# A change to a kernel

A Trainium2 kernel in raw Bass. Each change is traced through the code before it is run; then its result is given, and at the end why.

## The reference

~~~python
import numpy as np
import jax
import jax.numpy as jnp
def _softmax(x, axis=-1):
    return jax.nn.softmax(x, axis=axis)
def _gelu(x):
    return jax.nn.gelu(x, approximate=True)
def _silu(x):
    return jax.nn.silu(x)
def _sigmoid(x):
    return jax.nn.sigmoid(x)
def _layernorm(x, axis=-1, eps=1e-05):
    m = jnp.mean(x, axis=axis, keepdims=True)
    v = jnp.var(x, axis=axis, keepdims=True)
    return (x - m) / jnp.sqrt(v + eps)
def _scatter_add(tgt, idx, src, axis=0):
    return tgt.at[idx].add(src)
def _segment_sum(src, seg, n):
    return jax.ops.segment_sum(src, seg, n)
kernel_name = 'mk_macaron_d1_jaxref_r8_ea3c8a'
def setup_inputs(seed: int=0):
    np.random.seed(seed)
    _w = jnp.asarray
    def _L0_attn_setup():
        import jax, jax.numpy as jnp
        import numpy as np
        B, S, D_MODEL = (2, 256, 128)
        NUM_HEADS, ATTN_DIM = (16, 64)
        key = jax.random.key(seed)
        ks = jax.random.split(key, 9)
        scale = 1.0 / np.sqrt(D_MODEL)
        states = jax.random.normal(ks[0], (B, S, D_MODEL), dtype=jnp.float32)
        Wq = jax.random.normal(ks[1], (D_MODEL, NUM_HEADS * ATTN_DIM), dtype=jnp.float32) * scale
        bq = jnp.zeros((NUM_HEADS * ATTN_DIM,), dtype=jnp.float32)
        Wk = jax.random.normal(ks[2], (D_MODEL, NUM_HEADS * ATTN_DIM), dtype=jnp.float32) * scale
        bk = jnp.zeros((NUM_HEADS * ATTN_DIM,), dtype=jnp.float32)
        Wv = jax.random.normal(ks[3], (D_MODEL, NUM_HEADS * ATTN_DIM), dtype=jnp.float32) * scale
        bv = jnp.zeros((NUM_HEADS * ATTN_DIM,), dtype=jnp.float32)
        Wo = jax.random.normal(ks[4], (NUM_HEADS * ATTN_DIM, D_MODEL), dtype=jnp.float32) * scale
        bo = jnp.zeros((D_MODEL,), dtype=jnp.float32)
        return {'states': states, 'Wq': Wq, 'bq': bq, 'Wk': Wk, 'bk': bk, 'Wv': Wv, 'bv': bv, 'Wo': Wo, 'bo': bo}
    _L0_attn_in = _L0_attn_setup()
    def _L0_ffn_setup():
        import jax, jax.numpy as jnp
        import numpy as np
        B, S, D = (4, 256, 128)
        E = 8
        DFF = 512
        CAP_FACTOR = 1.25
        key = jax.random.key(seed)
        ks = jax.random.split(key, 4)
        std_gate = float(np.sqrt(0.1 / D))
        inputs = jax.random.normal(ks[0], (B, S, D), dtype=jnp.float32)
        gate_w = jax.random.normal(ks[1], (E, D), dtype=jnp.float32) * std_gate
        w1 = jax.random.normal(ks[2], (E, D, DFF), dtype=jnp.float32) * (1.0 / np.sqrt(D))
        b1 = jnp.zeros((E, DFF), dtype=jnp.float32)
        w2 = jax.random.normal(ks[3], (E, DFF, D), dtype=jnp.float32) * (1.0 / np.sqrt(DFF))
        b2 = jnp.zeros((E, D), dtype=jnp.float32)
        return {'inputs': inputs, 'gate_w': gate_w, 'w1': w1, 'b1': b1, 'w2': w2, 'b2': b2}
    _L0_ffn_in = _L0_ffn_setup()
    _d = {'L0_attn_states': _L0_attn_in['states'], 'L0_attn_Wq': _L0_attn_in['Wq'], 'L0_attn_bq': _L0_attn_in['bq'], 'L0_attn_Wk': _L0_attn_in['Wk'], 'L0_attn_bk': _L0_attn_in['bk'], 'L0_attn_Wv': _L0_attn_in['Wv'], 'L0_attn_bv': _L0_attn_in['bv'], 'L0_attn_Wo': _L0_attn_in['Wo'], 'L0_attn_bo': _L0_attn_in['bo'], 'L0_ffn_gate_w': _L0_ffn_in['gate_w'], 'L0_ffn_w1': _L0_ffn_in['w1'], 'L0_ffn_b1': _L0_ffn_in['b1'], 'L0_ffn_w2': _L0_ffn_in['w2'], 'L0_ffn_b2': _L0_ffn_in['b2']}
    _x0 = _d['L0_attn_states']
    _d['L0_attn_states'] = jax.random.normal(jax.random.fold_in(jax.random.key(seed), 1), (4, 512, 128), dtype=_x0.dtype)
    del _x0
    return _d
def reference(L0_attn_states, L0_attn_Wq, L0_attn_bq, L0_attn_Wk, L0_attn_bk, L0_attn_Wv, L0_attn_bv, L0_attn_Wo, L0_attn_bo, L0_ffn_gate_w, L0_ffn_w1, L0_ffn_b1, L0_ffn_w2, L0_ffn_b2):
    def _L0_attn_ref(states, Wq, bq, Wk, bk, Wv, bv, Wo, bo):
        import jax, jax.numpy as jnp
        import numpy as np
        B, S, D_MODEL = (2, 256, 128)
        NUM_HEADS, ATTN_DIM = (16, 64)
        b, s, _ = states.shape
        h, d = (NUM_HEADS, ATTN_DIM)
        def proj(W, bias):
            y = jnp.tanh(states @ W + bias)
            return y.reshape(b, s, h, d).transpose(0, 2, 1, 3)
        q, k, v = (proj(Wq, bq), proj(Wk, bk), proj(Wv, bv))
        alpha = jnp.einsum('bhqd,bhkd->bhqk', q, k) / jnp.sqrt(jnp.float32(d))
        causal = jnp.tril(jnp.ones((s, s), dtype=bool))
        alpha = jnp.where(causal, alpha, jnp.finfo(jnp.float32).min)
        alpha = jax.nn.softmax(alpha, axis=-1)
        ctx = jnp.einsum('bhqk,bhkd->bhqd', alpha, v)
        ctx = ctx.transpose(0, 2, 1, 3).reshape(b, s, h * d)
        return jnp.tanh(ctx @ Wo + bo)
    def _L0_ffn_ref(inputs, gate_w, w1, b1, w2, b2):
        import jax, jax.numpy as jnp
        import numpy as np
        B, S, D = (4, 256, 128)
        E = 8
        DFF = 512
        CAP_FACTOR = 1.25
        d_model = inputs.shape[-1]
        tokens = inputs.reshape(-1, d_model)
        T = tokens.shape[0]
        num_experts = gate_w.shape[0]
        capacity = int(np.ceil(CAP_FACTOR * T / num_experts))
        logits = jnp.einsum('td,ed->te', tokens.astype(jnp.float32), gate_w)
        probs = jax.nn.softmax(logits, axis=-1)
        expert_idx = jnp.argmax(probs, axis=-1)
        mask = jax.nn.one_hot(expert_idx, num_experts, dtype=jnp.float32)
        ranks = jnp.cumsum(mask, axis=0) - 1.0
        keep = (ranks < capacity) * mask
        pos = ranks.astype(jnp.int32)
        sec_mask = jax.nn.one_hot(pos, capacity, dtype=jnp.float32) * keep[:, :, None]
        combine_weights = probs[:, :, None] * sec_mask
        dispatch = jnp.einsum('tec,td->ecd', sec_mask, tokens)
        h = jax.nn.relu(jnp.einsum('ecd,edh->ech', dispatch, w1) + b1[:, None, :])
        expert_out = jnp.einsum('ech,ehd->ecd', h, w2) + b2[:, None, :]
        ans = jnp.einsum('tec,ecd->td', combine_weights, expert_out)
        return ans.reshape(inputs.shape)
    x = L0_attn_states
    x = x + 0.5 * _L0_ffn_ref(_layernorm(x, axis=-1), L0_ffn_gate_w, L0_ffn_w1, L0_ffn_b1, L0_ffn_w2, L0_ffn_b2)
    x = x + _L0_attn_ref(_layernorm(x, axis=-1), L0_attn_Wq, L0_attn_bq, L0_attn_Wk, L0_attn_bk, L0_attn_Wv, L0_attn_bv, L0_attn_Wo, L0_attn_bo)
    x = x + 0.5 * _L0_ffn_ref(_layernorm(x, axis=-1), L0_ffn_gate_w, L0_ffn_w1, L0_ffn_b1, L0_ffn_w2, L0_ffn_b2)
    return x
_drawn_inputs = setup_inputs
def setup_inputs(seed=0):
    import zlib
    import numpy as np
    out = dict(_drawn_inputs(seed))
    spreads = {'L0_attn_bq': (0.0, 0.685),
     'L0_attn_bk': (0.0, 0.8),
     'L0_attn_bv': (0.0, 0.1),
     'L0_attn_bo': (0.0, 0.1),
     'L0_ffn_b1': (0.0, 0.509),
     'L0_ffn_b2': (0.0, 0.385)}
    factors = {}
    for name, (base, spread) in spreads.items():
        noise = np.random.default_rng([zlib.crc32(name.encode()), seed]).standard_normal(out[name].shape)
        drawn = base * np.exp(spread * noise) if base else spread * noise
        out[name] = jnp.asarray(drawn.astype(out[name].dtype))
    for name, factor in factors.items():
        out[name] = (out[name] * factor).astype(out[name].dtype)
    return out
~~~

## The kernel

This version passes the check below. Parts that the changes do not touch are left out, as marked.

~~~python
from contextlib import ExitStack
import numpy as np
import concourse.bass as bass
from concourse import mybir
F32 = mybir.dt.float32
F16 = mybir.dt.float16
BF16 = mybir.dt.bfloat16
U32 = mybir.dt.uint32
ALU = mybir.AluOpType
ACT = mybir.ActivationFunctionType
X_AXIS = mybir.AxisListType.X
ABSMAX = bass.bass_isa.ReduceOp.max
P = 128
NTOK = 2048
NT = 16
GT = 4
NG = NT // GT
# ... lines 18 to 24 stand in the diff
DFF = 512
FT = DFF // P
NPAIR = 8
HD = 64
# ... lines 29 to 35 stand in the diff
POOL_LOWS = [(0, 0), (0, 1), (2, 0), (2, 1)]
V_LOWS = [(1, 0), (1, 1)]
X_STATS, X_APPLY, X_TURN = {0: 2, 1: 3}, {0: 1, 1: 2, 2: 3}, {1: 1, 2: 2, 3: 3}
B1_COL, BQ_COL, BK_COL, BO_COL, GW_COL, ROWS = 0, 32, 40, 48, 49, 57
class Steps:
    def __init__(self, eng, sem, base, total):
        self.eng, self.sem, self.base, self.total, self.k = eng, sem, base, total, 0
    def done(self, ins):
        self.k += 1
        ins.then_inc(self.sem, 1)
        self.eng.wait_ge(self.sem, self.base + self.k)
    def end(self):
        assert self.k == self.total, (self.k, self.total)
def macaron(nc, x_d, wq, bq, wk, bk, wv, bv, wo, bo, gate_w, w1, b1, w2, b2, out):
    ctx = ExitStack()
    with ctx:
        def sb(name, shape, dt):
            return ctx.enter_context(nc.sbuf_tensor(name, shape, dt))
        def bank(name):
            return ctx.enter_context(nc.psum_tensor(name, [P, 512], F32))
# ... lines 56 to 69 stand in the diff
        Wf = sb("Wf", [P, 4096], F32)
        WH = sb("WH", [P, 4096], F16)
        WL = sb("WL", [P, 4096], F16)
        bvf = sb("bvf", [P, 1024], F32)
        bvs = sb("bvs", [P, 1024], BF16)
# ... lines 75 to 81 stand in the diff
        lower = sb("lower", [P, P], BF16)
        maskn = sb("maskn", [P, P], BF16)
        pick = sb("pick", [P, E], F32)
        ebase = sb("ebase", [P, E], F32)
        tok = sb("tok", [P, NT], F32)
        number = sb("number", [P, NT], U32)
# ... lines 88 to 105 left out
        pr = sb("pr", [P, NT], F32)
# ... lines 107 to 110 left out
        base = sb("base", [P, NT], F32)
        keep = sb("keep", [P, NT], F32)
        slot = sb("slot", [P, NT], F32)
# ... lines 114 to 124 stand in the diff
        hT = [sb(f"hT{u}", [P, FT, CAP], F32) for u in range(2)]
        Y = [sb(f"Y{u}", [P, 3, P], F32) for u in range(2)]
# ... lines 127 to 138 left out
        CT = sb("CT", [P, NPAIR, GN], F32)
        yT = sb("yT", [P, GN], F32)
# ... lines 141 to 160 stand in the diff
            return S[done], len(lows) * s + lows.index((c, h)) + 1
        def score_bank(h, c):
# ... lines 163 to 221 stand in the diff
            pool.memset(identf[:], 0.0).then_inc(S["pool_const"], 1)
            pool.memset(identb[:], 0.0).then_inc(S["pool_const"], 1)
            pool.memset(onesb[:], 1.0).then_inc(S["pool_const"], 1)
            pool.memset(maskn[:], 0.0).then_inc(S["pool_const"], 1)
            pool.memset(lower[:], 1.0).then_inc(S["pool_const"], 1)
            pool.wait_ge(S["pool_const"], 5)
            for m in (identf, identb):
# ... lines 229 to 232 left out
            pool.affine_select(out=lower[:], in_=lower[:], compare_op=ALU.is_ge, fill=0.0, base=0,
                               pattern=[[1, P]], channel_multiplier=-1)
            pool.iota(pick[:], [[-1, E]], base=E, channel_multiplier=0, allow_small_or_imprecise_dtypes=True)
            pool.iota(ebase[:], [[CAP, E]], base=-1, channel_multiplier=0, allow_small_or_imprecise_dtypes=True)
            pool.iota(tok[:], [[P, NT]], base=SLOTS, channel_multiplier=1, allow_small_or_imprecise_dtypes=True)
            pool.iota(number[:], [[P, NT]], base=0, channel_multiplier=1)
# ... lines 239 to 265 stand in the diff
            pool.memset(bvs[:], 0.0).then_inc(S["bvs_zero"], 1)
            for u in range(2):
                pool.memset(Vh[u][:, :, :, HD:HD + 1], 1.0)
            pool.wait_ge(S["slots_empty"], 32)
            for k, (t0, tiles) in enumerate(FIRST):
                dispatch(k, 0, t0, tiles)
            pool.wait_ge(S["amax"], 1)
            pool.partition_all_reduce(am[:, 1:2], am[:, 0:1], P, ABSMAX).then_inc(S["amax_all"], 1)
            experts(0)
            def low(dst, src, hi, done):
                pool.tensor_tensor(dst, src, hi, ALU.subtract).then_inc(done, 1)
# ... lines 277 to 289 left out
                    p_low(i - 1, 1 - u)
                    v_low(i - 1, 1 - u)
# ... lines 292 to 298 stand in the diff
                step(0, r, score=r > 0)
                if r in X_STATS:
                    inv_std(NS + X_STATS[r], 0, GT)
            pool.wait_ge(S["slots_empty"], 64)
            for r in range(NPAIR):
                step(1, r)
                if r == 4:
                    batch_inv_std(0)
            for b in range(2, NG):
# ... lines 308 to 317 left out
        def _(act):
            act.sem_inc(S["yt"], 1)
            act.sem_inc(S["ct_ready"], 1)
            act.dma_start(rows[B1_COL:B1_COL + 32, :], b1.rearrange("e (t p) -> (e t) p", p=P)).then_inc(S["rows_in"], 16)
            act.dma_start(rows[BQ_COL:BQ_COL + 8, :], bq.rearrange("(r p) -> r p", p=P)).then_inc(S["rows_in"], 16)
            act.dma_start(rows[BK_COL:BK_COL + 8, :], bk.rearrange("(r p) -> r p", p=P)).then_inc(S["rows_in"], 16)
            act.dma_start(rows[BO_COL:BO_COL + 1, :], bo.rearrange("(r p) -> r p", p=P)).then_inc(S["rows_in"], 16)
            act.dma_start(rows[GW_COL:GW_COL + 8, :], gate_w).then_inc(S["rows_in"], 16)
            act.dma_start(b2bc[:], b2.rearrange("e d -> (e d)").partition_broadcast(P)).then_inc(S["b2_in"], 16)
            act.wait_ge(S["rt_ps"], 1)
            act.activation(RT[:], pj0[:, 0:ROWS], ACT.Copy).then_inc(S["rt_ready"], 1)
            for k, w in enumerate((wq, wk, wv)):
# ... lines 330 to 342 stand in the diff
            def exp_logits(n, k0, tiles):
                act.wait_ge(S["dl_ready"], n + 1)
                act.activation(el[:, k0:k0 + tiles], dl[:, k0:k0 + tiles], ACT.Exp).then_inc(S["el_ready"], 1)
            def split_x(g):
                act.wait_ge(S["xa_ps"], g + 1)
                act.activation(XH[:, GN * g:GN * g + GN], tT[:], ACT.Copy).then_inc(S["x_hi"], 1)
# ... lines 349 to 355 left out
            for k in range(3):
                if k == 0:
                    act.wait_ge(S["bv_zero"], 1)
                act.dma_start(bvf[32 * k:32 * k + 1, :], bv.rearrange("(a n) -> a n", a=1)).then_inc(S["bv_in"], 16)
# ... lines 360 to 362 left out
            def tanh_qk(i, r):
# ... lines 364 to 367 left out
                act.activation(Tq[u][:], pj0[:], ACT.Tanh, bias=RT[:, BQ_COL + r:BQ_COL + r + 1], scale=unscale).then_inc(S["tq"], 1)
                act.wait_ge(S["k_ps"], i + 1)
                act.activation(Tk[u][:], pj1[:], ACT.Tanh, bias=RT[:, BK_COL + r:BK_COL + r + 1], scale=unscale).then_inc(S["tk"], 1)
            def tanh_v(i, u):
# ... lines 372 to 374 left out
                act.activation(Tv[u][:], pj0[:], ACT.Tanh, scale=unscale).then_inc(S["tv"], 1)
# ... lines 376 to 381 left out
            def exps(s, u, c):
                a, n, _ = CHUNKS[c]
                for h in range(2):
# ... lines 385 to 387 left out
                    act.activation(Pf[u][h][:, a:a + n], score_bank(h, c)[:, 0:n], ACT.Exp, scale=0.125,
                                   bias=pshift[:]).then_inc(S["exp_done"], 1)
            def copy_ct(t, r):
                act.wait_ge(S["ct_ps"], t + 1)
                act.activation(CT[:, r, :], tT[:], ACT.Copy).then_inc(S["ct_ready"], 1)
            def out_tanh(b, ps):
                act.wait_ge(S["wo_ps"], b + 1)
                act.activation(yT[:], ps[:], ACT.Tanh, bias=RT[:, BO_COL:BO_COL + 1]).then_inc(S["yt"], 1)
# ... lines 396 to 427 left out
        def _(pe):
            mm = nc.tensor.matmul
            def transpose_group(src, ps, done):
                for t in range(GT):
                    last = nc.tensor.transpose(ps[:, P * t:P * t + P], src[:, t, 0:P], identf[:])
                last.then_inc(done, 1)
            def logits(g, at, ps, done):
                for t in range(GT):
                    o = E * (GT * at + t)
                    last = mm(ps[:, o:o + E], xT[:, P * (GT * g + t):P * (GT * g + t) + P], RT[:, GW_COL:GW_COL + E],
                              start=True, stop=True)
                if done:
                    last.then_inc(S["logit_ps"], 1)
            def rank_tokens(n, k0, tiles, ps):
                pe.wait_ge(S["mask_ready"], n + 1)
                mm(ps[:, 0:tiles * E], lower[:], mask[:, k0:k0 + tiles, :].rearrange("p t e -> p (t e)"), start=True, stop=False)
                for t in range(tiles - 1):
                    mm(ps[:, E * (t + 1):tiles * E].rearrange("p (t e) -> p t e", e=E), onesb[:],
                       mask[:, k0 + t:k0 + t + 1, :].broadcast_to([P, tiles - 1 - t, E]), start=False, stop=t == tiles - 2)
                for t in range(tiles):
# ... lines 448 to 490 stand in the diff
            pe.wait_ge(S["rt_ready"], 1)
            lbank, rbank = (pj0, cx, sc[2]), (pj1, sc[3], tT)
            def turn_first(g):
                pe.wait_ge(S["xn_ready"], g + 1)
                if g >= 2:
                    pe.wait_ge(S["xt_ready"], g - 1)
                transpose_group(XN[:, GT * g:GT * g + GT], sc[g % 2], S["xt_ps"])
            def first_logits(g, k):
                t0, tiles = FIRST[k]
# ... lines 500 to 513 left out
            def norm_x(g):
                pe.wait_ge(S["xa_ready"], g + 1)
                if g:
                    pe.wait_ge(S["x_lo"], g)
# ... lines 518 to 522 left out
            def qk(i, b, r):
                first = isinstance(i, int) and i == 0
                if r == 0:
                    pe.wait_ge(S["x_lo"], b + 1)
                if not first:
                    pe.wait_ge(S["tv"], i)
                for w, ps, done in ((0, pj0, "q_ps"), (1, pj1, "k_ps")):
                    if w and not first:
                        pe.wait_ge(S["tk"], i)
                    if w and r == 0 and not first:
                        pe.wait_ge(S["rank_read"], NS + b - 1)
                    for t, (wl, xl) in enumerate(TERMS):
                        last = mm(ps[:], wpart(w, wl, r), (XL if xl else XH)[:, bass.ds(GN * b, GN)],
                                  start=t == 0, stop=t == 2)
                    last.then_inc(S[done], 1)
            def v(i, b, r):
                pe.wait_ge(S["tq"], i + 1)
                for t in range(GT):
# ... lines 541 to 543 left out
                    last = mm(o, onesb[:], bvs[:, P * r:P * r + P], start=False, stop=True)
                last.then_inc(S["v_ps"], 1)
            def scores(s, u, c, bank_read=None):
                first = isinstance(s, int) and s == 0
# ... lines 548 to 562 left out
                for h in range(2):
                    for kt in kts:
                        o = KOFF[kt] - a
                        last = mm(score_bank(h, c)[:, o:o + P], identb[:], maskn[:], start=False, stop=kt == kts[-1])
                    last.then_inc(S["s_ps"], 1)
            def context(c, u, h):
# ... lines 569 to 575 left out
                for qt in range(GT):
                    o = (HD + 1) * qt
                    for kt in range(qt + 1):
# ... lines 579 to 581 left out
                        last = mm(cx[:, o:o + HD + 1], Pl[u][h][:, a:a + P], Vh[u][:, kt, h, :], start=False, stop=kt == qt)
                last.then_inc(S["ctx_ps"], 1)
# ... lines 584 to 589 left out
            def project_out(b, ps, first=0, end=NPAIR):
                tt_free(NPAIR * b + end)
                for r in range(first, end):
                    last = mm(ps[:], Wf[:, 3072 + P * r:3072 + P * r + P], CT[:, r, :], start=r == 0, stop=r == NPAIR - 1)
                if end == NPAIR:
                    last.then_inc(S["wo_ps"], 1)
            def turn_out(b):
                pe.wait_ge(S["yt"], b + 2)
                for t in range(GT):
                    last = nc.tensor.transpose(tT[:, P * t:P * t + P], yT[:, P * t:P * t + P], identf[:])
# ... lines 600 to 606 stand in the diff
            def rank_batch(b, ps):
                rank_tokens(NS + b, 0, GT, ps)
# ... lines 609 to 638 left out
            pe.wait_ge(S["w_split"], E)
            pe.wait_ge(S["bv_ready"], 8)
# ... lines 641 to 657 left out
            pe.wait_ge(S["rank_read"], NS + NG - 1)
# ... lines 659 to 672 left out
        def _(dve):
            cnt = {"ln": 0}
            def ln_stats(n, first_tile, k0, tiles):
                s = Steps(dve, S["stat_step"], 2 * n, 2)
                dve.memset(spare[:], 0.0)
                for t in range(tiles):
                    last = dve.bn_stats(st[:, k0 + t, :], X[:, bass.ds(first_tile + t, 1), :].rearrange("p a d -> p (a d)"))
                s.done(last)
                dve.memset(spare[:], 0.0)
                for t in range(k0, k0 + tiles):
                    last = dve.bn_aggr(mv[:, t, :], st[:, t, :])
                s.done(last)
                a = slice(k0, k0 + tiles)
                dve.tensor_scalar(ve[:, a], mv[:, a, 1], EPS, None, ALU.add).then_inc(S["var_ready"], 1)
# ... lines 687 to 695 left out
            def ln_apply(dst, first_tile, k0, tiles, done):
                for t in range(tiles):
                    xt = X[:, bass.ds(first_tile + t, 1), :].rearrange("p a d -> p (a d)")
                    last = dve.tensor_scalar(dst[:, t, 0:P], xt, mv[:, k0 + t, 0:1], rstd[:, k0 + t:k0 + t + 1],
                                             ALU.subtract, ALU.mult)
                last.then_inc(done, 1)
# ... lines 702 to 713 left out
            def place(s, n, first_tile, k0, tiles, ps):
                a = slice(k0, k0 + tiles)
                every = lambda v: v[:].unsqueeze(1).broadcast_to([P, tiles, E])
                tiles_at = bass.ds(first_tile, tiles)
# ... lines 718 to 720 left out
                s.done(dve.tensor_tensor(pos[:, a], ps[:, 0:tiles * E].rearrange("p (t e) -> p t e", e=E), every(carry), ALU.add))
                dve.tensor_reduce(base[:, a], bases[:, a], X_AXIS, ALU.add)
                dve.tensor_tensor(carry[:], carry[:], ps[:, tiles * E:(tiles + 1) * E], ALU.add).then_inc(S["rank_read"], 1)
                s.done(dve.tensor_tensor(ranks[:, a], pos[:, a], mask[:, a], ALU.mult))
                s.done(dve.tensor_reduce(rank[:, a], ranks[:, a], X_AXIS, ALU.add))
                dve.tensor_scalar(keep[:, a], rank[:, a], float(CAP), None, ALU.is_le)
# ... lines 727 to 788 stand in the diff
                ln_stats(k, FIRST[k][0], *FIRST[k])
            def first_apply(k):
                t0, tiles = FIRST[k]
                ln_scale(k, t0, tiles)
                for t in range(t0, t0 + tiles, GT):
                    ln_apply(XN[:, t:t + GT], t, t, GT, S["xn_ready"])
# ... lines 795 to 797 left out
            def first_place(k):
                place(steps[k], k, FIRST[k][0], *FIRST[k], (pj1, sc[3], tT)[k])
            first_stats(0)
            first_stats(1)
            first_apply(0)
            first_stats(2)
# ... lines 804 to 810 stand in the diff
            first_choose(1)
            first_place(1)
# ... lines 813 to 815 left out
            dve.wait_ge(S["w_in"], 64)
            s = Steps(dve, S["wscale"], 0, 8)
# ... lines 818 to 820 left out
            dve.tensor_tensor(am[:, 0:1], am[:, 0:1], am[:, 7:8], ALU.max).then_inc(S["amax"], 1)
            dve.wait_ge(S["amax_all"], 1)
# ... lines 823 to 828 left out
            dve.wait_ge(S["b2_in"], 16)
            experts(0)
            dve.wait_ge(S["bv_in"], 48)
            dve.wait_ge(S["bvs_zero"], 1)
            s = Steps(dve, S["bv_ready"], 0, 8)
# ... lines 834 to 838 left out
            s.done(dve.tensor_copy(bvs[0:32, :], bvt[0:32, :]))
            s.done(dve.tensor_copy(bvs[32:64, :], bvu[32:64, :]))
# ... lines 841 to 848 stand in the diff
                if g:
                    dve.wait_ge(S["xa_ps"], g)
                ln_apply(xa, GT * g, 0, GT, S["xa_ready"])
            def x_low(g):
                dve.wait_ge(S["x_hi"], g + 1)
                dve.tensor_tensor(XL[:, GN * g:GN * g + GN], tT[:], XH[:, GN * g:GN * g + GN], ALU.subtract).then_inc(S["x_lo"], 1)
# ... lines 855 to 871 left out
            def normalise(c, u, h):
# ... lines 873 to 878 left out
                dve.tensor_tensor(cn[u][:, :, HD * h:HD * h + HD], heads[:, :, 0:HD],
                                  rden[h][:].unsqueeze(2).broadcast_to([P, GT, HD]), ALU.mult).then_inc(S["ctxn"], 1)
# ... lines 881 to 897 left out
            def add_out(b):
                dve.wait_ge(S["yt_ps"], b + 1)
                xg = X[:, bass.ds(GT * b, GT), :]
                dve.tensor_tensor(xg, xg, tT[:].rearrange("p (t d) -> p t d", d=P), ALU.add).then_inc(S["x_added"], 1)
# ... lines 902 to 910 stand in the diff
                        x_low(X_TURN[r])
                    if r in X_APPLY:
# ... lines 913 to 936 left out
            norm_batch(NG, NG - 1)
            s = Steps(dve, S["route_step"], ROUTE_STEPS * (NS + NG - 1), ROUTE_STEPS)
# ... lines 939 to 946 stand in the diff
    import concourse.bacc as bacc
# ... lines 948 to 958 left out
~~~

## The check

Each version is built for the chip and then run in the instruction-level simulator with its race detector on. The run must end, and the outputs must be finite and agree with the reference within bounds. A version can fail by a data race, a semaphore race, a deadlock, NaN or inf, wrong values, a read of memory that it has not written, or a refusal by the build. The simulator fills memory that was never written with NaN and refuses most reads of bytes that still belong to an earlier tile. The race detector takes semaphore waits and drains, with what follows from them, as order. Queue order serves between TensorE's matmuls and transposes, except in the row-tile case below; on another engine it does not order a compute instruction's write after an earlier compute instruction's read, whatever the distance. It also counts as data races, when nothing orders them, two engines on one PSUM bank and 32-partition quadrant, reads included; two matmuls from different row tiles of one tiling mode into one bank and quadrant; and two Pool instructions in which different Q7 cores both read or both write the same 16 partitions, the cores being counted from each operand's start partition. A wait on an engine's compute instruction covers its earlier compute instructions. Most reads of SBUF or PSUM bytes last written under another tensor's name are refused, padding included.

## Change 1, to the kernel above

~~~diff
--- before.py
+++ after.py
@@ -18,7 +18,9 @@
 GN = GT * P
 FIRST = ((0, 4), (4, 4), (8, 8))
 NS = len(FIRST)
-ROW = P + 1
+NUM, WT, RES, ROW = P, P + 1, P + 2, 2 * P + 2
+HEAD = RES
+NXE = 4
 E = 8
 CAP = 320
 SLOTS = E * CAP
@@ -29,7 +31,7 @@
 EPS = 1e-5
 NEG = -30000.0
 LN_PSHIFT = float(np.log(16.0))
-ROUTE_STEPS = 13
+ROUTE_STEPS = 12
 KOFF = [0, 512, 1024, 896]
 CHUNKS = [(0, 512, [0]), (512, 512, [1, 3]), (1024, 256, [2])]
 ORDER = [(c, h) for c in range(3) for h in range(2)]
@@ -56,14 +58,14 @@
         def sem(name):
             return ctx.enter_context(nc.semaphore(name))
         disp = [nc.dram_tensor(f"disp{k}", [SLOTS + NTOK, ROW], F32, kind="Internal").ap() for k in range(2)]
-        ytok = [nc.dram_tensor(f"ytok{k}", [NTOK + SLOTS, P], F32, kind="Internal").ap() for k in range(2)]
+        xmid = nc.dram_tensor("xmid", [NTOK + SLOTS, P], F32, kind="Internal").ap()
         x_v = x_d.rearrange("b s d -> (b s) d").rearrange("(t p) d -> p t d", p=P)
         out_v = out.rearrange("b s d -> (b s) d").rearrange("(t p) d -> p t d", p=P)
-        y_v = [y[0:NTOK, :].rearrange("(t p) d -> p t d", p=P) for y in ytok]
-        X = sb("X", [P, NT, P], F32)
+        out_rows = out.rearrange("b s d -> (b s) d")
+        xmid_v = xmid[0:NTOK, :].rearrange("(t p) d -> p t d", p=P)
         XN = sb("XN", [P, NT, ROW], F32)
+        X = XN[:, :, RES:ROW]
         xa = sb("xa", [P, GT, P], F32)
-        G = sb("G", [P, NT, P], F32)
         xT = sb("xT", [P, NT * P], F32)
         XH = sb("XH", [P, NT * P], F16)
         XL = sb("XL", [P, NT * P], F16)
@@ -75,7 +77,7 @@
         b2bc = sb("b2bc", [P, E * P], F32)
         rows = sb("rows", [ROWS, P], F32)
         RT = sb("RT", [P, ROWS], F32)
-        empty = sb("empty", [P, SLOTS // P, ROW], F32)
+        empty = sb("empty", [P, SLOTS // P, HEAD], F32)
         identf = sb("identf", [P, P], F32)
         identb = sb("identb", [P, P], BF16)
         onesb = sb("onesb", [P, P], BF16)
@@ -114,11 +116,8 @@
         sd = sb("sd", [P, NT], F32)
         sk = sb("sk", [P, NT], F32)
         carry = sb("carry", [P, E], F32)
-        wts = sb("wts", [P, NT], F32)
         idx = sb("idx", [P, NT], U32)
-        XE = [sb(f"XE{u}", [P, 3, ROW], F32) for u in range(2)]
-        nxt = [sb(f"nxt{u}", [P, 3], U32) for u in range(2)]
-        who = [sb(f"who{u}", [P, 3], U32) for u in range(2)]
+        XE = [sb(f"XE{v}", [P, 3, ROW], F32) for v in range(NXE)]
         W1 = [sb(f"W1_{u}", [P, DFF], F32) for u in range(2)]
         W2 = [sb(f"W2_{u}", [P, FT, P], F32) for u in range(2)]
         xeT = sb("xeT", [P, CAP], F32)
@@ -141,20 +140,23 @@
         sc = [bank(f"sc{i}") for i in range(4)]
         pj0, pj1, cx, tT = bank("pj0"), bank("pj1"), bank("cx"), bank("tT")
         hbank = sc
-        names = """w_in rows_in b2_in bv_in slots_empty consts bvs_zero bv_zero pool_const rt_ps rt_ready
+        names = """w_in rows_in b2_in bv_in slots_empty rows_kept consts bvs_zero bv_zero pool_const rt_ps rt_ready
             carry0 stat_step scale_step var_ready rs_pow xn_ready xa_ready xa_ps xt_ps xt_ready
             logit_ps dl_ready el_ready mask_ready rank_ps rank_read route_step idx_ready scattered
-            w1_in0 w1_in1 w2_in0 w2_in1 xe_in0 xe_in1 xe_ps xe_ready h_ps h_ready y_ps y_ready y_sc0 y_sc1
-            kept combined passed amax amax_all wscale bv_ready w_split w_ready
+            w1_in0 w1_in1 w2_in0 w2_in1 xe_ps xe_ready h_ps h_ready y_ps y_bias y_ready y_sc0 y_sc1
+            passed amax amax_all wscale bv_ready w_split w_ready
             q_ps k_ps v_ps tq tk tv v_hi v_lo
             s_ps exp_done p_hi p_lo_v p_lo_p ctx_ps rden_ready ctxn ct_ps ct_ready wo_ps yt yt_ps x_added
-            x_hi x_lo out_done""".split()
+            x_hi x_lo""".split()
         S = {n: sem(n) for n in names}
         w1_in, w2_in = [S["w1_in0"], S["w1_in1"]], [S["w2_in0"], S["w2_in1"]]
-        xe_in, y_sc = [S["xe_in0"], S["xe_in1"]], [S["y_sc0"], S["y_sc1"]]
+        y_sc = [S["y_sc0"], S["y_sc1"]]
+        xe_in = [sem(f"xe_in{v}") for v in range(NXE)]
         half = lambda h: slice(HD * h, HD * h + HD)
         gsem = [sem(f"gathered{g}") for g in range(NG)]
         x_in = [sem(f"x_in{k}") for k in range(NS)]
+        def scattered_by(n):
+            return y_sc[n % 2], 48 * (n // 2 + 1)
         block = ctx.enter_context(nc.Block())
         def low_part(s, h, c):
             done, lows = ("p_lo_p", POOL_LOWS) if (c, h) in POOL_LOWS else ("p_lo_v", V_LOWS)
@@ -163,59 +165,55 @@
             return sc[2 * h + (c == 1)]
         @block.sync
         def _(sp):
-            def load_w1(e, u):
-                sp.dma_start(W1[u][:], w1[bass.ds(e, 1), :, :].rearrange("a d f -> (a d) f")).then_inc(w1_in[u], 16)
-            def load_w2(e, u):
-                sp.dma_start(W2[u][:], w2[bass.ds(e, 1), :, :].rearrange("a (t p) d -> p (a t) d", p=P)).then_inc(w2_in[u], 16)
-            def load_tokens(e, u, phase):
-                d = disp[phase]
-                sp.dma_start(XE[u][:, 0:2, :], d[bass.ds(e * CAP, 2 * P), :].rearrange("(p j) d -> p j d", j=2)).then_inc(xe_in[u], 16)
-                sp.dma_start(XE[u][0:CAP - 2 * P, 2, :], d[bass.ds(e * CAP + 2 * P, CAP - 2 * P), :]).then_inc(xe_in[u], 16)
+            def load_w1(e):
+                sp.dma_start(W1[e % 2][:], w1[e, :, :]).then_inc(w1_in[e % 2], 16)
+            def load_w2(e):
+                sp.dma_start(W2[e % 2][:], w2[e, :, :].rearrange("(t p) d -> p t d", p=P)).then_inc(w2_in[e % 2], 16)
+            def load_tokens(e, phase):
+                d, v = disp[phase], e % NXE
+                sp.dma_start(XE[v][:, 0:2, :], d[e * CAP:e * CAP + 2 * P, :].rearrange("(p j) d -> p j d", j=2)).then_inc(xe_in[v], 16)
+                sp.dma_start(XE[v][0:CAP - 2 * P, 2, :], d[e * CAP + 2 * P:(e + 1) * CAP, :]).then_inc(xe_in[v], 16)
             def fill(phase):
-                sp.dma_start(disp[phase][0:SLOTS, :].rearrange("(p j) d -> p j d", p=P), empty[:]).then_inc(S["slots_empty"], 16)
-                sp.dma_start(ytok[phase][0:NTOK, :].rearrange("(p j) d -> p j d", p=P), empty[:, 0:NT, 0:P]).then_inc(S["slots_empty"], 16)
+                sp.dma_start(disp[phase][0:SLOTS, 0:HEAD].rearrange("(p j) d -> p j d", p=P), empty[:]).then_inc(S["slots_empty"], 16)
+                sp.dma_start(disp[phase][0:SLOTS, RES:ROW].rearrange("(p j) d -> p j d", p=P), empty[:, :, 0:P]).then_inc(S["slots_empty"], 16)
             for k, (t0, tiles) in enumerate(FIRST):
                 sp.dma_start(X[:, t0:t0 + tiles, :], x_v[:, t0:t0 + tiles, :]).then_inc(x_in[k], 16)
+            sp.wait_ge(S["consts"], 2)
+            fill(0)
             for phase in range(2):
+                n0 = E * phase
                 if phase:
                     sp.wait_ge(S["y_ps"], E)
-                else:
-                    sp.wait_ge(S["consts"], 2)
-                    fill(0)
-                for u in range(2):
-                    load_w1(u, u)
-                    load_w2(u, u)
+                for e in range(2):
+                    load_w1(e)
+                    load_w2(e)
                 if phase:
                     fill(1)
+                    for g in range(NG):
+                        sp.wait_ge(S["x_added"], g + 1)
+                        sp.dma_start(out_v[:, GT * g:GT * g + GT, :], X[:, GT * g:GT * g + GT, :]).then_inc(S["rows_kept"], 16)
+                else:
+                    for k in range(NS):
+                        sp.wait_ge(x_in[k], 16)
+                    sp.dma_start(xmid_v, X[:]).then_inc(S["rows_kept"], 16)
                 sp.wait_ge(S["scattered"], 16 * NT * (phase + 1))
-                load_tokens(0, 0, phase)
-                load_tokens(1, 1, phase)
-                n0 = E * phase
-                def first_layer(e, u):
-                    sp.wait_ge(S["xe_ready"], n0 + e + 1)
-                    load_tokens(e + 2, u, phase)
-                    sp.wait_ge(S["h_ps"], FT * (n0 + e + 1))
-                    load_w1(e + 2, u)
-                def second_layer(e, u):
-                    sp.wait_ge(S["y_ps"], n0 + e + 1)
-                    load_w2(e + 2, u)
-                first_layer(0, 0)
-                with sp.Fori(0, E // 2 - 2) as ee:
-                    first_layer(2 * ee + 1, 1)
-                    second_layer(2 * ee, 0)
-                    first_layer(2 * ee + 2, 0)
-                    second_layer(2 * ee + 1, 1)
-                first_layer(E - 3, 1)
-                second_layer(E - 4, 0)
-                second_layer(E - 3, 1)
-                for u in range(2):
-                    sp.wait_ge(y_sc[u], 48 * (E // 2) * (phase + 1))
-                for g in range(NG):
-                    sp.dma_start(G[:, GT * g:GT * g + GT, :], y_v[phase][:, GT * g:GT * g + GT, :]).then_inc(gsem[g], 16)
-            with sp.Fori(0, NG) as g:
-                sp.wait_ge(S["combined"], NG + 1 + g)
-                sp.dma_start(out_v[:, bass.ds(GT * g, GT), :], X[:, bass.ds(GT * g, GT), :]).then_inc(S["out_done"], 16)
-            sp.wait_ge(S["out_done"], 16 * NG)
+                for e in range(NXE):
+                    load_tokens(e, phase)
+                for e in range(E):
+                    if e + 2 < E:
+                        sp.wait_ge(S["h_ps"], FT * (n0 + e + 1))
+                        load_w1(e + 2)
+                    if 1 <= e < E - 1:
+                        sp.wait_ge(S["y_ps"], n0 + e)
+                        load_w2(e + 1)
+                    if e >= 2 and e + 2 < E:
+                        sp.wait_ge(*scattered_by(n0 + e - 2))
+                        load_tokens(e + 2, phase)
+                for e in range(E - 2, E):
+                    sp.wait_ge(*scattered_by(n0 + e))
+                if not phase:
+                    for g in range(NG):
+                        sp.dma_start(X[:, GT * g:GT * g + GT, :], xmid_v[:, GT * g:GT * g + GT, :]).then_inc(gsem[g], 16)
         @block.gpsimd
         def _(pool):
             pool.memset(mhalf[:], -0.5)
@@ -239,27 +237,28 @@
             pool.memset(pshift[:], LN_PSHIFT).then_inc(S["consts"], 1)
             pool.memset(empty[:], 0.0).then_inc(S["pool_const"], 1)
             pool.wait_ge(S["pool_const"], 6)
-            pool.iota(empty[:, :, P:ROW].bitcast(U32), [[1, SLOTS // P], [1, 1]], base=NTOK,
+            pool.iota(empty[:, :, NUM:WT].bitcast(U32), [[1, SLOTS // P], [1, 1]], base=NTOK,
                       channel_multiplier=SLOTS // P).then_inc(S["consts"], 1)
             def inv_std(n, k0, tiles):
                 a = slice(k0, k0 + tiles)
                 pool.wait_ge(S["var_ready"], n + 1)
                 pool.tensor_tensor(r0[:, a], ve[:, a], mhalf[:, a], ALU.pow).then_inc(S["rs_pow"], 1)
-            def dispatch(n, phase, k0, tiles):
+            def dispatch(n, phase, first_tile, tiles):
                 pool.wait_ge(S["idx_ready"], n + 1)
                 pool.sem_inc(S["passed"], 1)
-                for t in range(k0, k0 + tiles):
-                    pool.indirect_dma_start(disp[phase], bass.IndirectOffsetOnAxis(ap=idx[:, t:t + 1], axis=0),
-                                            XN[:, t, :], None).then_inc(S["scattered"], 16)
+                for t in range(tiles):
+                    pool.indirect_dma_start(disp[phase], bass.IndirectOffsetOnAxis(ap=idx[:, first_tile + t:first_tile + t + 1], axis=0),
+                                            XN[:, first_tile + t, :], None).then_inc(S["scattered"], 16)
             def experts(phase):
-                with pool.Fori(0, E // 2) as ee:
-                    for u in range(2):
-                        pool.wait_ge(S["y_ready"], E * phase + 2 * ee + u + 1)
-                        pool.sem_inc(S["passed"], 1)
-                        for j in range(3):
-                            m = min(P, CAP - P * j)
-                            pool.indirect_dma_start(ytok[phase], bass.IndirectOffsetOnAxis(ap=who[u][0:m, j:j + 1], axis=0),
-                                                    Y[u][0:m, j, :], None).then_inc(y_sc[u], 16)
+                rows, kept = ((xmid, 16), (out_rows, 16 * (NG + 1)))[phase]
+                pool.wait_ge(S["rows_kept"], kept)
+                for e in range(E):
+                    pool.wait_ge(S["y_ready"], E * phase + e + 1)
+                    for j in range(3):
+                        m = min(P, CAP - P * j)
+                        pool.indirect_dma_start(rows, bass.IndirectOffsetOnAxis(ap=XE[e % NXE][0:m, j, NUM:WT].bitcast(U32), axis=0),
+                                                Y[e % 2][0:m, j, :], None, bounds_check=(NTOK + SLOTS, NTOK)[phase] - 1,
+                                                oob_is_err=False).then_inc(y_sc[e % 2], 16)
             for k, (t0, tiles) in enumerate(FIRST):
                 inv_std(k, t0, tiles)
             pool.memset(bvf[:], 0.0).then_inc(S["bv_zero"], 1)
@@ -292,7 +291,7 @@
             def batch_inv_std(b):
                 inv_std(NS + NG + b, 0, GT)
             def batch_dispatch(b):
-                dispatch(NS + b, 1, 0, GT)
+                dispatch(NS + b, 1, GT * b, GT)
             inv_std(NS, 0, GT)
             inv_std(NS + 1, 0, GT)
             for r in range(NPAIR):
@@ -330,13 +329,11 @@
                 act.dma_start(Wf[:, 1024 * k:1024 * (k + 1)], w).then_inc(S["w_in"], 16)
             act.dma_start(Wf[:, 3072:4096].rearrange("p (r d) -> p r d", d=P), wo.rearrange("(r p) d -> p r d", p=P)).then_inc(S["w_in"], 16)
             def experts(phase):
-                with act.Fori(0, E // 2) as ee:
-                    for u in range(2):
-                        for ft in range(FT):
-                            k = FT * (2 * ee + u) + ft
-                            act.wait_ge(S["h_ps"], FT * E * phase + k + 1)
-                            act.activation(hT[u][:, ft, :], hbank[ft][:, 0:CAP], ACT.Relu,
-                                           bias=RT[:, bass.ds(B1_COL + k, 1)]).then_inc(S["h_ready"], 1)
+                for k in range(FT * E):
+                    e, ft = divmod(k, FT)
+                    act.wait_ge(S["h_ps"], FT * E * phase + k + 1)
+                    act.activation(hT[e % 2][:, ft, :], hbank[ft][:, 0:CAP], ACT.Relu,
+                                   bias=RT[:, B1_COL + k:B1_COL + k + 1]).then_inc(S["h_ready"], 1)
             def copy_xt(n, g, ps):
                 act.wait_ge(S["xt_ps"], n + 1)
                 act.activation(xT[:, GN * g:GN * g + GN], ps[:], ACT.Copy).then_inc(S["xt_ready"], 1)
@@ -448,43 +445,42 @@
                     last = mm(ps[:, tiles * E:(tiles + 1) * E], onesb[:], mask[:, k0 + t, :], start=t == 0, stop=t == tiles - 1)
                 last.then_inc(S["rank_ps"], 1)
             def experts(phase):
-                def tokens(n, u, cnt):
-                    pe.wait_ge(xe_in[u], 32 * (cnt + 1))
-                    nc.tensor.transpose(tT[:, 0:P], XE[u][:, 0, 0:P], identf[:])
-                    nc.tensor.transpose(tT[:, P:2 * P], XE[u][:, 1, 0:P], identf[:])
+                n0, loads = E * phase, E // 2 * phase
+                def tokens(e):
+                    v = e % NXE
+                    pe.wait_ge(xe_in[v], 32 * (E // NXE * phase + e // NXE + 1))
+                    nc.tensor.transpose(tT[:, 0:P], XE[v][:, 0, 0:P], identf[:])
+                    nc.tensor.transpose(tT[:, P:2 * P], XE[v][:, 1, 0:P], identf[:])
                     m = CAP - 2 * P
-                    nc.tensor.transpose(tT[:, 2 * P:CAP], XE[u][0:m, 2, 0:P], identf[0:m, 0:m]).then_inc(S["xe_ps"], 1)
-                def hidden(n, u, cnt, first=False):
-                    pe.wait_ge(w1_in[u], 16 * (cnt + 1))
-                    pe.wait_ge(S["xe_ready"], n + 1)
+                    nc.tensor.transpose(tT[:, 2 * P:CAP], XE[v][0:m, 2, 0:P], identf[0:m, 0:m]).then_inc(S["xe_ps"], 1)
+                def hidden(e):
+                    pe.wait_ge(w1_in[e % 2], 16 * (loads + e // 2 + 1))
+                    pe.wait_ge(S["xe_ready"], n0 + e + 1)
                     for ft in range(FT):
-                        if not first:
-                            pe.wait_ge(S["h_ready"], FT * (n - 1) + ft + 1)
-                        mm(hbank[ft][:, 0:CAP], W1[u][:, P * ft:P * ft + P], xeT[:], start=True, stop=True).then_inc(S["h_ps"], 1)
-                def outputs(n, u, cnt):
-                    pe.wait_ge(w2_in[u], 16 * (cnt + 1))
-                    ybank = (pj0, pj1)[u]
+                        if e:
+                            pe.wait_ge(S["h_ready"], FT * (n0 + e - 1) + ft + 1)
+                        mm(hbank[ft][:, 0:CAP], W1[e % 2][:, P * ft:P * ft + P], xeT[:], start=True, stop=True).then_inc(S["h_ps"], 1)
+                def outputs(e):
+                    pe.wait_ge(w2_in[e % 2], 16 * (loads + e // 2 + 1))
+                    if e >= 2:
+                        pe.wait_ge(S["y_bias"], n0 + e - 1)
+                    ybank = (pj0, pj1)[e % 2]
                     for j, m in enumerate((P, P, CAP - 2 * P)):
                         for ft in range(FT):
                             if j == 0:
-                                pe.wait_ge(S["h_ready"], FT * n + ft + 1)
-                            last = mm(ybank[0:m, P * j:P * j + P], hT[u][:, ft, P * j:P * j + m], W2[u][:, ft, :],
+                                pe.wait_ge(S["h_ready"], FT * (n0 + e) + ft + 1)
+                            last = mm(ybank[0:m, P * j:P * j + P], hT[e % 2][:, ft, P * j:P * j + m], W2[e % 2][:, ft, :],
                                       start=ft == 0, stop=ft == FT - 1)
                     last.then_inc(S["y_ps"], 1)
-                n0, c0 = E * phase, E // 2 * phase
-                tokens(n0, 0, c0)
-                hidden(n0, 0, c0, first=True)
-                tokens(n0 + 1, 1, c0)
-                with pe.Fori(0, E // 2 - 1) as ee:
-                    for u in range(2):
-                        n = n0 + 2 * ee + u
-                        hidden(n + 1, 1 - u, c0 + ee + u)
-                        tokens(n + 2, u, c0 + ee + 1)
-                        outputs(n, u, c0 + ee)
-                hidden(n0 + E - 1, 1, c0 + E // 2 - 1)
-                outputs(n0 + E - 2, 0, c0 + E // 2 - 1)
-                pe.wait_ge(S["y_ready"], n0 + E - 2)
-                outputs(n0 + E - 1, 1, c0 + E // 2 - 1)
+                tokens(0)
+                hidden(0)
+                tokens(1)
+                for e in range(E):
+                    if e + 1 < E:
+                        hidden(e + 1)
+                    if e + 2 < E:
+                        tokens(e + 2)
+                    outputs(e)
             pe.wait_ge(S["consts"], 1)
             pe.wait_ge(S["rows_in"], 80)
             nc.tensor.transpose(pj0[:, 0:ROWS], rows[:], identf[0:ROWS, 0:ROWS]).then_inc(S["rt_ps"], 1)
@@ -600,7 +596,7 @@
                 last.then_inc(S["yt_ps"], 1)
             def turn_batch(b):
                 pe.wait_ge(S["xn_ready"], NG + b + 1)
-                transpose_group(XN, tT, S["xt_ps"])
+                transpose_group(XN[:, GT * b:GT * b + GT], tT, S["xt_ps"])
             def route_logits(b, ps):
                 pe.wait_ge(S["xt_ready"], NG + b + 1)
                 logits(0, 0, ps, True)
@@ -727,62 +723,47 @@
                 s.done(dve.tensor_tensor(slot[:, a], rank[:, a], base[:, a], ALU.add))
                 s.done(dve.tensor_tensor(sd[:, a], slot[:, a], tok[:, tiles_at], ALU.subtract))
                 s.done(dve.tensor_tensor(sk[:, a], sd[:, a], keep[:, a], ALU.mult))
-                dve.tensor_tensor(idx[:, a], sk[:, a], tok[:, tiles_at], ALU.add).then_inc(S["idx_ready"], 1)
+                dve.tensor_tensor(idx[:, tiles_at], sk[:, a], tok[:, tiles_at], ALU.add)
                 dve.wait_ge(S["el_ready"], n + 1)
                 s.done(dve.tensor_reduce(se[:, a], el[:, a], X_AXIS, ALU.add))
                 s.done(dve.reciprocal(pr[:, a], se[:, a]))
-                s.done(dve.scalar_tensor_tensor(wts[:, tiles_at], pr[:, a], 0.5, keep[:, a], ALU.mult, ALU.mult))
+                dve.scalar_tensor_tensor(XN[:, tiles_at, WT], pr[:, a], 0.5, keep[:, a], ALU.mult, ALU.mult).then_inc(S["idx_ready"], 1)
                 s.end()
             def experts(phase):
-                m = CAP - 2 * P
-                def tokens(n, u, cnt):
-                    dve.wait_ge(xe_in[u], 32 * (cnt + 1))
-                    dve.tensor_copy(nxt[u][:, 0:2], XE[u][:, 0:2, P:ROW].rearrange("p j a -> p (j a)").bitcast(U32))
-                    dve.tensor_copy(nxt[u][0:m, 2:3], XE[u][0:m, 2, P:ROW].bitcast(U32))
-                    dve.wait_ge(S["xe_ps"], n + 1)
+                m, n0 = CAP - 2 * P, E * phase
+                def tokens(e):
+                    dve.wait_ge(S["xe_ps"], n0 + e + 1)
                     dve.tensor_copy(xeT[:], tT[:, 0:CAP]).then_inc(S["xe_ready"], 1)
-                def keep_numbers(n, u, cnt):
-                    dve.wait_ge(S["xe_ready"], n + 1)
-                    if not (isinstance(cnt, int) and cnt == 0):
-                        dve.wait_ge(y_sc[u], 48 * cnt)
-                    dve.tensor_copy(who[u][:, 0:2], nxt[u][:, 0:2])
-                    dve.tensor_copy(who[u][0:m, 2:3], nxt[u][0:m, 2:3]).then_inc(S["kept"], 1)
-                def outputs(n, e, u):
+                def outputs(e):
+                    n, u, v = n0 + e, e % 2, e % NXE
                     yb = (pj0, pj1)[u]
+                    bias = b2bc[:, P * e:P * e + P]
                     dve.wait_ge(S["y_ps"], n + 1)
-                    bias = b2bc[:, bass.ds(P * e, P)]
+                    if n >= 2:
+                        dve.wait_ge(*scattered_by(n - 2))
                     dve.tensor_tensor(Y[u][:, 0:2, :], yb[:, 0:2 * P].rearrange("p (j d) -> p j d", j=2),
                                       bias.unsqueeze(1).broadcast_to([P, 2, P]), ALU.add)
-                    dve.tensor_tensor(Y[u][0:m, 2, :], yb[0:m, 2 * P:3 * P], b2bc[0:m, bass.ds(P * e, P)],
-                                      ALU.add).then_inc(S["y_ready"], 1)
+                    dve.tensor_tensor(Y[u][0:m, 2, :], yb[0:m, 2 * P:3 * P], b2bc[0:m, P * e:P * e + P],
+                                      ALU.add).then_inc(S["y_bias"], 1)
+                    dve.wait_ge(S["y_bias"], n + 1)
+                    for j, k in enumerate((P, P, m)):
+                        last = dve.scalar_tensor_tensor(Y[u][0:k, j, :], Y[u][0:k, j, :], XE[v][0:k, j, WT:RES],
+                                                        XE[v][0:k, j, RES:ROW], ALU.mult, ALU.add)
+                    last.then_inc(S["y_ready"], 1)
                 def split_weights(e):
-                    part = bass.ds(512 * e, 512)
+                    part = slice(512 * e, 512 * e + 512)
                     dve.tensor_scalar(WH[:, part], Wf[:, part], am[:, 4:5], None, ALU.mult).then_inc(S["w_ready"], 1)
                     dve.wait_ge(S["w_ready"], e + 1)
                     dve.scalar_tensor_tensor(WL[:, part], Wf[:, part], am[:, 4:5], WH[:, part], ALU.mult,
                                              ALU.subtract).then_inc(S["w_split"], 1)
-                n0, c0 = E * phase, E // 2 * phase
-                tokens(n0, 0, c0)
-                tokens(n0 + 1, 1, c0)
-                def pair(ee, last):
-                    for u in range(2):
-                        e = 2 * ee + u
-                        keep_numbers(n0 + e, u, c0 + ee)
-                        if not last:
-                            dve.wait_ge(S["kept"], n0 + e + 1)
-                            tokens(n0 + e + 2, u, c0 + ee + 1)
-                        if phase == 0:
-                            split_weights(e)
-                        outputs(n0 + e, e, u)
-                pair(0, False)
-                with dve.Fori(1, E // 2 - 1) as ee:
-                    pair(ee, False)
-                pair(E // 2 - 1, True)
-            def combine(phase, g):
-                dve.wait_ge(gsem[g], 16 * (phase + 1))
-                for t in range(GT * g, GT * g + GT):
-                    last = dve.scalar_tensor_tensor(X[:, t, :], G[:, t, :], wts[:, t:t + 1], X[:, t, :], ALU.mult, ALU.add)
-                last.then_inc(S["combined"], 1)
+                tokens(0)
+                tokens(1)
+                for e in range(E):
+                    if e + 2 < E:
+                        tokens(e + 2)
+                    if phase == 0:
+                        split_weights(e)
+                    outputs(e)
             dve.memset(carry[:], 0.0).then_inc(S["carry0"], 1)
             def first_stats(k):
                 dve.wait_ge(x_in[k], 16)
@@ -804,7 +785,7 @@
             first_apply(1)
             dve.wait_ge(S["consts"], 2)
             dve.wait_ge(S["carry0"], 1)
-            dve.tensor_copy(XN[:, :, P:ROW].rearrange("p t a -> p (t a)").bitcast(U32), number[:])
+            dve.tensor_copy(XN[:, :, NUM].bitcast(U32), number[:])
             first_choose(0)
             first_apply(2)
             first_place(0)
@@ -841,8 +822,7 @@
             s.done(dve.tensor_copy(bvs[64:96, :], bvr[64:96, :]))
             s.end()
             def x_stats(g):
-                combine(0, g)
-                dve.wait_ge(S["combined"], g + 1)
+                dve.wait_ge(gsem[g], 16)
                 ln_stats(NS + g, GT * g, 0, GT)
             def x_apply(g):
                 ln_scale(NS + g, 0, GT)
@@ -902,9 +882,7 @@
                 dve.wait_ge(S["x_added"], b + 1)
             def norm_batch(n, g):
                 ln_scale(NS + NG - 1 + n, 0, GT)
-                dve.wait_ge(S["scattered"], 16 * (NT + GT * g))
-                dve.tensor_copy(XN[:, 0:GT, P:ROW].rearrange("p t a -> p (t a)").bitcast(U32), number[:, bass.ds(GT * g, GT)])
-                ln_apply(XN, GT * g, 0, GT, S["xn_ready"])
+                ln_apply(XN[:, GT * g:GT * g + GT], GT * g, 0, GT, S["xn_ready"])
             for r in range(NPAIR):
                 def between():
                     if r in X_TURN:
@@ -939,8 +917,6 @@
             choose(s, NS + NG - 1, 0, GT, sc[1])
             batch_place(NG - 1, s, sc[3])
             experts(1)
-            for g in range(NG):
-                combine(1, g)
 _INS = ["L0_attn_states", "L0_attn_Wq", "L0_attn_bq", "L0_attn_Wk", "L0_attn_bk", "L0_attn_Wv", "L0_attn_bv",
         "L0_attn_Wo", "L0_attn_bo", "L0_ffn_gate_w", "L0_ffn_w1", "L0_ffn_b1", "L0_ffn_w2", "L0_ffn_b2"]
 def kernel(**inputs):
~~~

### Trace

1. The hunks, in order.
- Constants: `ROW` goes from 129 to 258, with `NUM`=128, `WT`=129, `RES`=130, `HEAD`=130, `NXE`=4; `ROUTE_STEPS` 13 to 12.
- Memory: `ytok`, `G`, `wts`, `nxt`, `who` go; `xmid` arrives; `X` becomes `XN[:, :, RES:ROW]`; `XE` gets four buffers; `empty` has rows of 130.
- Semaphores: `kept`, `combined`, `out_done` go; `rows_kept`, `y_bias` and four `xe_in` arrive; `scattered_by` is added.
- SP: unrolled; it copies `X` to `xmid` or `out`, and gathers `X` back after phase 0.
- Pool: the scatters take their numbers from `XE`; phase 1 has a bounds check; `batch_dispatch` indexes `GT * b`.
- ACT and PE experts: unrolled; PE gains a `y_bias` wait; `turn_batch` takes group b.
- DVE: `place` writes `XN[..., WT]`; `outputs` multiplies and adds the residual; `combine` goes; `norm_batch` loses its `scattered` wait.

2. Space. `X`+`XN`+`G` were 8192+8256+8192=24640 B per partition and `XN` is now 16·258·4=16512. `XE` grows from 3096 to 12384, `empty` by 80, and the small tensors give back 112. The net growth is 1128 B. The whole total is not printed, so no sum can be formed; the growth is small.

3. Is each scattered row complete? A row has columns 0:128 from `ln_apply`, `NUM` from `tensor_copy(XN[:, :, NUM]...)`, `WT` from `place`, and `RES:ROW` from the load that `x_in[k]` guards. `idx_ready` now rises on the `WT` write, the last one in `place`; a wait on it also covers the `idx` add and everything earlier on DVE. The dispatch therefore reads written bytes only.

4. `s.done` calls in `place`: exactly one went, the one on `wts`, and `ROUTE_STEPS` falls by one. That STT no longer has a DVE wait. Can the next batch overwrite `keep` or `pr` while it still reads them? In the next `place`, `s.done` on `pos` waits for a later DVE instruction before `keep` is written, and that covers the STT. Closed.

5. Slots. `fill` writes columns 0:130 and 130:258 of rows 0..2559, so all bytes. Row p·20+j gets number 2048+20p+j, weight 0 and residual 0. Two DMAs give 32, then 64, matching both Pool waits. An empty slot yields Y·0+0, sent to an `xmid` row from 2048 up (4608 rows exist); in phase 1 the limit 2047 with `oob_is_err=False` drops it. A token over capacity keeps the value that the plain copy put in `xmid` or `out`.

6. Is that copy ordered before the scatters? Phase 0 has one `rows_kept` DMA, and Pool waits for 16. Phase 1 adds four after `x_added`, and Pool waits for 80, which is the full count. The phase 1 increments follow the phase 0 scatters through SP's last `scattered_by`, so they cannot meet the first wait.

7. `xe_in[v]` gets 32 per load. PE waits 32·(2·phase+e//4+1): e=0 gives 32, e=4 gives 64, and phase 1's e=7 gives 128. Load 4 into `XE[0]` follows `scattered_by(0)` = `y_sc[0]` ≥ 48. By then the transposes, the DVE reads before `y_ready` and the scatter's number reads are over.

8. Can increments of expert 2 fill that 48 early? Expert 2's scatters need `y_ready` 3, and DVE reaches it only after its own `scattered_by(0)`. Expert 0's three DMAs have fully landed by then. In phase 1, n=8 waits for `scattered_by(6)`=192, and n=14 waits 384, the final total. The Trainium skill's DMA page says that only the full count means landed, and each wait is a full count.

9. Deadlock, run by hand. PE does tokens 0, hidden 0, tokens 1, then hidden 1, tokens 2, outputs 0; hidden 2, tokens 3, outputs 1; hidden 3, tokens 4, outputs 2. SP at e=2 waits `h_ps` 12, `y_ps` 2 and `scattered_by(0)`, then loads tokens 4. DVE runs `outputs(0)` before `tokens(4)`, so that scatter can go. At e=5, SP needs `h_ps` 24, `y_ps` 5 and `scattered_by(3)`; outputs 4 and DVE's outputs 3 both precede tokens 7. At e=6 it needs `y_ps` 6 and loads W2 for expert 7. No cycle appears.

10. Banks. `outputs(e)` from e=2 waits `y_bias` n0+e−1, the bias add of expert e−2 that reads the same bank. `tokens(e+2)` on `tT` follows `hidden(e+1)`, whose `xe_ready` wait covers the previous copy. `hT[e % 2]` is rewritten only after `h_ps` of hidden e, which PE issues after outputs e−2; the Trainium skill's TensorE page states that matmuls complete in program order.

11. `Y` on DVE. The bias adds are followed by `wait_ge(S["y_bias"], n + 1)` before the in-place STT reads them. `XE` reads carry no direct DMA wait now, but `xe_ps` comes after PE's `xe_in` wait. All operands start at partition 0, and the third block uses 64 partitions, the ones loaded.

12. The removed `scattered` wait in `norm_batch`: does a phase 0 scatter still read `XN` when phase 1 rewrites it? SP waits `scattered` 256 before any token load, and later issues the gathers that raise `gsem`; `x_stats` waits `gsem[g]`. The order follows. In phase 1 each batch has its own tiles and its own `idx` columns, so no earlier scatter reads them.

13. The gather overwrites `X`. Readers were the scatters (waited), the `xmid` copy (through `rows_kept`, Pool and `y_sc`) and DVE before `idx_ready`. The `xmid` copy reads columns 130:258 while DVE may write 0:128 of the same tiles; these bytes are disjoint.

14. The view. `X[:, bass.ds(...,1), :].rearrange("p a d -> p (a d)")` merges a dimension of size 1 over a non-dense row. The old code merged a trailing size-1 dimension with stride 129, so it shows that size 1 is handled in one place; the outer case is plausible but not shown. Whether b or g is a loop register in the unprinted batch loops, where plain slices now stand, and whether anything waits on `passed`, is not printed.

15. Weighing. No printed line leaves a race, a short count or an unwritten byte. The riskiest new access is the reload of `XE[v]` while its numbers steer scatters, closed by `sp.wait_ge(*scattered_by(n0 + e - 2))`. What remains is a modest build risk in the strided view and slices. The forecast is a pass.

Verdict before the run: it passes the check (chance of passing: 77 in 100).

### Result

The version passed the check. It also gave the right result on a Trainium2 chip.

## Why change 1 passed

A near version produced NaN or inf:

~~~text
NonfiniteError: disp0 has 3456 nan elements, 5.232558139534884%
~~~

From that version to this one (the hunks that bear on the fault; 3 others are left out):

~~~diff
--- before.py
+++ after.py
@@ -176,4 +176,5 @@
             def fill(phase):
                 sp.dma_start(disp[phase][0:SLOTS, 0:HEAD].rearrange("(p j) d -> p j d", p=P), empty[:]).then_inc(S["slots_empty"], 16)
+                sp.dma_start(disp[phase][0:SLOTS, RES:ROW].rearrange("(p j) d -> p j d", p=P), empty[:, :, 0:P]).then_inc(S["slots_empty"], 16)
             for k, (t0, tiles) in enumerate(FIRST):
                 sp.dma_start(X[:, t0:t0 + tiles, :], x_v[:, t0:t0 + tiles, :]).then_inc(x_in[k], 16)
@@ -265,7 +266,7 @@
             for u in range(2):
                 pool.memset(Vh[u][:, :, :, HD:HD + 1], 1.0)
-            pool.wait_ge(S["slots_empty"], 16)
+            pool.wait_ge(S["slots_empty"], 32)
             for k, (t0, tiles) in enumerate(FIRST):
-                dispatch(k, 0, t0, t0, tiles)
+                dispatch(k, 0, t0, tiles)
             pool.wait_ge(S["amax"], 1)
             pool.partition_all_reduce(am[:, 1:2], am[:, 0:1], P, ABSMAX).then_inc(S["amax_all"], 1)
@@ -298,5 +299,5 @@
                 if r in X_STATS:
                     inv_std(NS + X_STATS[r], 0, GT)
-            pool.wait_ge(S["slots_empty"], 32)
+            pool.wait_ge(S["slots_empty"], 64)
             for r in range(NPAIR):
                 step(1, r)
~~~

Empty slots were the easiest place to break. `load_tokens` reads whole rows of `ROW` = 258 floats, and the 2048 tokens that `dispatch` scatters cannot fill all 2560 slots. The residual columns `RES:ROW` are new in this change, so the old whole-row fill no longer covers everything: `empty` is only `HEAD` = 130 wide. The second line of `fill`, `disp[phase][0:SLOTS, RES:ROW]`, writes the other 128 columns. Pool then waits `slots_empty` for 32 before phase 0's scatters and 64 before phase 1's, the full count of two DMAs per phase.

The near version lacks that line and waits for 16 and 32. Its message fits the gap exactly: 3456 is 27 rows of 128 floats, and 3456 over 5.232558139534884% is 66048 = 256 · 258, the size of one load of `XE[v][:, 0:2, :]`. So 27 of those 256 slots held no token and kept unwritten residuals. Which expert it was is not named.

The rule comes from the check: memory never written holds NaN. On a chip those bytes would be whatever was there. By the code, an empty slot's result goes to a row past `NTOK` or is dropped, so harm there is unclear; not run for the near version.

The trace in hindsight. Step 5 decided it: it counted columns 0:130 and 130:258 and both waits, with step 3 covering filled rows. Step 8 has one false count: "n=14 waits 384, the final total". DVE's `outputs` at n=14 waits `scattered_by(12)`, 48 · 7 = 336; 384 is `scattered_by(14)`, which SP waits for at the end. Each expert still adds 48, so the argument stands. The build and run settle step 14's doubt about the strided `X` view and the slices in the batch loops, and step 2's unformed space total. Step 14 also left open, on unprinted lines, what waits on `passed`; the run found no fault there.

To carry over. When a change widens a DRAM row that is scattered sparsely and loaded whole, check that the pre-fill covers every new column of the slots that no scatter reaches, and that the waits count each added fill DMA.
